# A change to a kernel

A Trainium2 kernel in raw Bass. Each change is traced through the code before it is run; then its result is given, and at the end why.

## The inputs

The reference program's inputs, by name, type and shape:

~~~text
L0_attn_x: float32 [2, 1024, 512]
L0_attn_Wq: float32 [512, 512]
L0_attn_Wk: float32 [512, 512]
L0_attn_Wv: float32 [512, 512]
L0_attn_Wg: float32 [512, 512]
L0_attn_Wo: float32 [512, 512]
L0_attn_gamma: float32 [512]
L0_attn_beta: float32 [512]
L0_ffn_base_w: float32 [512, 512]
L0_ffn_base_b: float32 [512]
L0_ffn_router_w: float32 [8, 512]
L0_ffn_router_b: float32 [8]
L0_ffn_lora_A: float32 [8, 512, 16]
L0_ffn_lora_B: float32 [8, 16, 512]
L1_attn_Wq: float32 [512, 512]
L1_attn_Wk: float32 [512, 512]
L1_attn_Wv: float32 [512, 512]
L1_attn_Wo: float32 [512, 512]
L1_attn_Wbeta: float32 [512, 16]
L1_attn_ln_w: float32 [16, 32]
L1_attn_ln_b: float32 [16, 32]
L1_attn_Wg1: float32 [512, 32]
L1_attn_Wg2: float32 [32, 512]
L1_attn_norm_w: float32 [512]
L1_ffn_gate_weight: float32 [16, 512]
L1_ffn_e_score_correction_bias: float32 [16]
L1_ffn_gate_proj: float32 [16, 352, 512]
L1_ffn_up_proj: float32 [16, 352, 512]
L1_ffn_down_proj: float32 [16, 512, 352]
L1_ffn_shared_gate_w: float32 [704, 512]
L1_ffn_shared_up_w: float32 [704, 512]
L1_ffn_shared_down_w: float32 [512, 704]
~~~

## The kernel

This version passes the check below. Parts that the changes do not touch are left out, as marked.

~~~python
from contextlib import ExitStack
import numpy as np
import concourse.bass as bass
from concourse import mybir
ALU = mybir.AluOpType
ACT = mybir.ActivationFunctionType
F32 = mybir.dt.float32
F32R = mybir.dt.float32r
U32 = mybir.dt.uint32
AX = mybir.AxisListType.X
P = 128
B, L, D, H = 2, 1024, 512, 16
DH = D // H
KC = D // P
NT = L // P
HG = P // DH
# ... lines 17 to 19 left out
TTT = 16
# ... lines 21 to 23 left out
class Counter:
    def __init__(self, nc, name, per):
        self.sem, self.per = nc.alloc_semaphore(name=name), per
    def now(self, i):
        return i * self.per + self.per
    def last(self, i):
        return i * self.per
    def part(self, i, k):
        return i * self.per + k
class Phase:
    def __init__(self, nc, name):
        self.nc, self.name, self.counters, self.stack = nc, name, [], ExitStack()
    def counter(self, name, per=1):
        s = Counter(self.nc, f"{self.name}_{name}", per)
        self.counters.append(s)
        return s
    def counters_of_two(self, name, per=1):
        return [self.counter(f"{name}{b}", per) for b in range(2)]
    def sb(self, name, shape, dt=F32):
        return self.stack.enter_context(self.nc.sbuf_tensor(f"{self.name}_{name}", shape, dt))
    def sb2(self, name, shape, dt=F32):
# ... lines 45 to 56 left out
        last = pe.matmul(out, hi(c), wlo(c), start=False, stop=stop and c == n - 1, skip_group_check=True)
# ... lines 58 to 121 left out
def gated_recurrence(nc, K, bank, a):
# ... lines 123 to 128 left out
    ph = Phase(nc, "gla")
    PJ, BK = bank[0:4], bank[4:8]
    ident = ph.sb("ident", [P, P])
# ... lines 132 to 141 left out
    QT, KT = ph.sb2("QT", [P, KC, P]), ph.sb2("KT", [P, KC, P])
# ... lines 143 to 159 left out
    zeroed = ph.counter("zeroed", 2)
    def x1_rows(i, b):
        return a["x1"][bass.ds((i * 2 + (b - 2)) * P, P), :]
    with nc.Block() as block:
# ... lines 164 to 200 left out
        def _(act):
            act.wait_ge(consts.sem, consts.now(1))
            nc.scalar.preload_act_table_set("natural_log_exp_and_others")
            with act.Fori(1, NT + 1) as i:
# ... lines 205 to 223 left out
                def turned(b):
# ... lines 225 to 228 left out
                    nc.scalar.copy(KT[b][:].rearrange("p c t -> p (c t)"), BK[3][:]).then_inc(s["KT"][b].sem, 1)
# ... lines 230 to 251 left out
        def _(dve):
            dve.wait_ge(consts.sem, consts.now(1))
            with dve.Fori(1, NT + 1) as i:
                def split_x(b):
# ... lines 256 to 259 left out
                    nc.vector.tensor_tensor(xTl[b][:], xT[b][:], xTh[b][:].bitcast(F32), ALU.subtract).then_inc(s["xl"][b].sem, 1)
                def gate(b):
                    dve.wait_ge(s["lz"][b].sem, s["lz"][b].now(i))
                    dve.wait_ge(s["x1_out"][b].sem, s["x1_out"][b].last(i))
                    nc.vector.scalar_tensor_tensor(g[b][:], PJ[0][:], 0.0, az[b][:], ALU.min, ALU.subtract).then_inc(s["g"][b].sem, 1)
# ... lines 265 to 271 left out
                def states(b):
                    for c in range(NSUB):
                        dve.wait_ge(s["kv"][b].sem, s["kv"][b].part(i, c + 1))
                        dve.wait_ge(s["Sh"][b].sem, s["Sh"][b].part(i, c + 1))
                        nc.vector.tensor_tensor(kvm[b][:], BK[2 + c % 2][:].rearrange("p (c n) -> p c n", c=KC),
                                                heads[:].unsqueeze(1).to_broadcast([P, KC, P]), ALU.mult).then_inc(s["kvm"][b].sem, 1)
                def masked(b, banks):
                    for j in range(HG):
                        dve.wait_ge(s["A"][b].sem, s["A"][b].part(i, j + 1))
                        nc.vector.tensor_tensor(Am[b][:, j], BK[banks[j]][:].rearrange("p (c n) -> p c n", c=KC),
                                                causal[:].unsqueeze(1).to_broadcast([P, KC, P]), ALU.mult).then_inc(s["Am"][b].sem, 1)
# ... lines 283 to 287 left out
                def split_y(b):
# ... lines 289 to 291 left out
                    nc.vector.tensor_tensor(yTl[b][:].rearrange("p c t -> p (c t)"), enR[b][:],
                                            yTh[b][:].bitcast(F32).rearrange("p c t -> p (c t)"), ALU.subtract).then_inc(s["yTl"][b].sem, 1)
# ... lines 294 to 319 left out
        def _(pe):
            pe.wait_ge(consts.sem, consts.now(1))
            with pe.Fori(1, NT + 1) as i:
# ... lines 323 to 359 left out
                def key_values(b):
                    pe.wait_ge(s["V"][b].sem, s["V"][b].now(i))
                    pe.wait_ge(s["KT"][b].sem, s["KT"][b].now(i))
                    pe.wait_ge(s["QT"][b].sem, s["QT"][b].now(i))
                    for c in range(NSUB):
                        if c >= 2:
                            pe.wait_ge(s["kvm"][b].sem, s["kvm"][b].part(i, c - 1))
                        for m in range(KC):
                            last = pe.matmul(BK[2 + c % 2][:, m * P:(m + 1) * P],
                                             Kr[b][c * SUB:(c + 1) * SUB, m * P:(m + 1) * P],
                                             V[b][c * SUB:(c + 1) * SUB, m * P:(m + 1) * P], start=True, stop=True,
                                             skip_group_check=True)
                        last.then_inc(s["kv"][b].sem, 1)
                def scores(b, banks, free):
                    pe.wait_ge(s["KT"][b].sem, s["KT"][b].now(i))
                    for j in range(HG):
# ... lines 376 to 379 left out
                        last.then_inc(s["A"][b].sem, 1)
# ... lines 381 to 396 left out
                def outputs(b):
                    bk = BK[(0, 1)[b]]
                    pe.wait_ge(s["Am"][b].sem, s["Am"][b].part(i, HG))
# ... lines 400 to 446 left out
def lora_and_projections(nc, K, bank, a):
# ... lines 448 to 455 left out
    ph = Phase(nc, "ffn")
    bk = [bank[0:4], bank[4:8]]
    ident = ph.sb("ident", [P, P])
# ... lines 459 to 470 left out
    te = ph.sb2("te", [P, HG, KC, DH + 1])
# ... lines 472 to 484 left out
    with nc.Block() as block:
# ... lines 486 to 488 left out
        def _(sp):
            for t, src in ((ident, K["ident"]), (base_b, a["base_b"]), (router_b, a["router_b"]), (order, K["order"]),
                           (wg2, a["Wg2"])):
                sp.dma_start(t[:], src).then_inc(consts.sem, 16)
            with sp.Fori(1, NT + 1) as i:
# ... lines 494 to 497 left out
                for b in range(2):
                    for made, buf, name in (("x2", x2, "x2"), ("q3", q3, "q3"), ("qT", qT, "qT"), ("kT", kT, "kT")):
                        sp.wait_ge(s[made][b].sem, s[made][b].now(i))
                        sp.dma_start(rows(name, i, b), buf[b][:]).then_inc(s["stored"][b].sem, 16)
                    sp.wait_ge(s["te"][b].sem, s["te"][b].now(i))
                    sp.wait_ge(s["eta2"][b].sem, s["eta2"][b].now(i))
                    sp.dma_start(rows("te", i, b), te[b][:].rearrange("p j g d -> p (j g d)")).then_inc(s["stored"][b].sem, 16)
                    sp.wait_ge(s["sg"][b].sem, s["sg"][b].now(i))
                    sp.dma_start(rows("sg", i, b), sg[b][:]).then_inc(s["stored"][b].sem, 16)
            for b in range(2):
                sp.wait_ge(s["stored"][b].sem, s["stored"][b].now(NT))
        @block.gpsimd
        def _(pool):
            ph.credit(pool)
            pool.wait_ge(consts.sem, consts.now(1))
            with pool.Fori(1, NT + 1) as i:
# ... lines 514 to 517 left out
                for b in range(2):
                    pool.wait_ge(s["eta"][b].sem, s["eta"][b].now(i))
                    sig = kw[b][:, 5].rearrange("p (g j) -> p g j", g=KC)
                    pool.wait_ge(s["stored"][b].sem, s["stored"][b].last(i))
# ... lines 522 to 524 left out
        def _(act):
            act.wait_ge(consts.sem, consts.now(1))
            with act.Fori(1, NT + 1) as i:
                def lead_x1(b):
                    act.wait_ge(s["x1T"][b].sem, s["x1T"][b].now(i))
                    nc.scalar.copy(xh[b][:].rearrange("p c t -> p (c t)"), bk[b][0][:]).then_inc(s["x1h"][b].sem, 1)
# ... lines 531 to 533 left out
                def lead_mid(b):
                    act.wait_ge(s["midT"][b].sem, s["midT"][b].now(i))
                    nc.scalar.copy(mh[b][:], bk[b][3][:, 0:P]).then_inc(s["mh"][b].sem, 1)
                def lead_x2(b):
                    act.wait_ge(s["x2T"][b].sem, s["x2T"][b].now(i))
                    nc.scalar.copy(xh[b][:].rearrange("p c t -> p (c t)"), bk[b][0][:]).then_inc(s["x2h"][b].sem, 1)
                def squares(b):
                    act.wait_ge(s["bg"][b].sem, s["bg"][b].now(i))
                    nc.scalar.copy(g1[b][:], bk[b][1][:, H:H + DH]).then_inc(s["g1"][b].sem, 1)
# ... lines 543 to 548 left out
                def silus(b):
                    act.wait_ge(s["q"][b].sem, s["q"][b].now(i))
                    act.wait_ge(s["stored"][b].sem, s["stored"][b].last(i))
                    nc.scalar.activation(q3[b][:], bk[b][2][:], ACT.Silu).then_inc(s["q3"][b].sem, 1)
                    nc.scalar.activation(kw[b][:, 5], bk[b][1][:, 0:H], ACT.Sigmoid).then_inc(s["eta"][b].sem, 1)
                def turned(b):
                    act.wait_ge(s["qTp"][b].sem, s["qTp"][b].now(i))
                    nc.scalar.copy(qT[b][:], bk[b][1][:]).then_inc(s["qT"][b].sem, 1)
                    act.wait_ge(s["kTp"][b].sem, s["kTp"][b].now(i))
                    nc.scalar.copy(kT[b][:], bk[b][2][:]).then_inc(s["kT"][b].sem, 1)
                    act.wait_ge(s["g1Tp"][b].sem, s["g1Tp"][b].now(i))
                    nc.scalar.copy(g1T[b][:], bk[b][3][0:DH, 0:P]).then_inc(s["g1T"][b].sem, 1)
# ... lines 561 to 579 left out
        def _(dve):
            dve.wait_ge(consts.sem, consts.now(1))
            with dve.Fori(1, NT + 1) as i:
                def trail_x1(b):
                    dve.wait_ge(s["x1h"][b].sem, s["x1h"][b].now(i))
                    nc.vector.tensor_tensor(xl[b][:].rearrange("p c t -> p (c t)"), bk[b][0][:],
                                            xh[b][:].bitcast(F32).rearrange("p c t -> p (c t)"), ALU.subtract).then_inc(s["x1l"][b].sem, 1)
                def step(name, b, ins):
                    ins.then_inc(s[name][b].sem, 1)
                    dve.wait_ge(s[name][b].sem, s[name][b].now(i))
                def route(b):
# ... lines 591 to 604 left out
                    nc.vector.tensor_tensor(mid[b][:].rearrange("p (e r) -> p e r", e=EXPERTS),
                                            bk[b][1][:, 0:P].rearrange("p (e r) -> p e r", e=EXPERTS),
                                            ex[b][:].unsqueeze(2).to_broadcast([P, EXPERTS, RANK]), ALU.mult).then_inc(s["mid"][b].sem, 1)
                def trail_mid(b):
                    dve.wait_ge(s["mh"][b].sem, s["mh"][b].now(i))
                    nc.vector.tensor_tensor(ml[b][:], bk[b][3][:, 0:P], mh[b][:].bitcast(F32), ALU.subtract).then_inc(s["ml"][b].sem, 1)
                def norm_x(b):
                    dve.wait_ge(s["ffn"][b].sem, s["ffn"][b].now(i))
                    dve.wait_ge(s["xb"][b].sem, s["xb"][b].now(i))
                    dve.wait_ge(s["stored"][b].sem, s["stored"][b].last(i))
# ... lines 615 to 618 left out
                def trail_x2(b):
                    dve.wait_ge(s["x2h"][b].sem, s["x2h"][b].now(i))
                    nc.vector.tensor_tensor(xl[b][:].rearrange("p c t -> p (c t)"), bk[b][0][:],
                                            xh[b][:].bitcast(F32).rearrange("p c t -> p (c t)"), ALU.subtract).then_inc(s["x2l"][b].sem, 1)
                def keys(b):
# ... lines 624 to 634 left out
                    nc.vector.tensor_tensor(te[b][:, :, :, 0:DH].rearrange("p j g d -> p g j d"), by_chunk(bk[b][0][:]),
                                            by_chunk(kn[b][:]), ALU.subtract).then_inc(s["te"][b].sem, 1)
# ... lines 637 to 649 left out
        def _(pe):
            pe.wait_ge(consts.sem, consts.now(1))
            with pe.Fori(1, NT + 1) as i:
# ... lines 653 to 666 left out
                def lora(b):
                    pe.wait_ge(s["mid"][b].sem, s["mid"][b].now(i))
                    pe.wait_ge(s["g1T"][b].sem, s["g1T"][b].last(i))
                    pe.transpose(bk[b][3][:, 0:P], mid[b][:], ident[:]).then_inc(s["midT"][b].sem, 1)
# ... lines 671 to 680 left out
                def turns(b):
# ... lines 682 to 685 left out
                    pe.transpose(bk[b][3][0:DH, 0:P], g1[b][:], ident[:]).then_inc(s["g1Tp"][b].sem, 1)
                    pe.wait_ge(s["g1T"][b].sem, s["g1T"][b].now(i))
                    pe.wait_ge(s["te"][b].sem, s["te"][b].now(i))
                    pe.matmul(bk[b][0][:], g1T[b][:], wg2[:], start=True, stop=True).then_inc(s["gt"][b].sem, 1)
                for b in range(2):
                    pe.wait_ge(s["sg"][b].sem, s["sg"][b].last(i))
                    turn(b, x1[b], bk[b][0], "x1_in", "x1T")
                ffn(0)
                ffn(1)
                lora(0)
                lora(1)
                turn(0, x2[0], bk[0][0], "x2", "x2T")
                projections(0)
                turn(1, x2[1], bk[1][0], "x2", "x2T")
                projections(1)
                turns(0)
                turns(1)
    ph.end()
    top.close()
def ttt_recurrence(nc, K, bank, a):
# ... lines 706 to 747 stand in the diff
                sp.wait_ge(s["blocks"].sem, s["blocks"].last(i))
                for b in range(B):
# ... lines 750 to 756 stand in the diff
                        src = rows.rearrange("(c t) (j e) -> j t c e", t=TTT, j=HG)[j]
                        r = b * R64 + j * TTT
                        sp.dma_start(te[r:r + TTT].rearrange("t c g e -> t c (g e)"), src).then_inc(s["te"].sem, 16)
        @block.gpsimd
# ... lines 761 to 795 stand in the diff
                    act.wait_ge(s["s2"].sem, s["s2"].part(i, n + 1))
# ... lines 797 to 803 stand in the diff
                        act.wait_ge(s["stored"].sem, s["stored"].last(i))
                    nc.scalar.copy(qh[:, n].rearrange("p b g e -> p (b g e)"), bQ[0:R64, 0:2 * P]).then_inc(s["qh"].sem, 1)
                act.wait_ge(s["qh"].sem, s["qh"].now(i))
                for b in range(B):
                    for j in range(HG):
                        rows = a["qh"][bass.ds((i * 2 + (b - 2)) * P, P), :]
                        act.dma_start(rows.rearrange("(c t) (j e) -> j t c e", t=TTT, j=HG)[j],
                                      qh[j * TTT:(j + 1) * TTT, :, b].rearrange("t c g e -> t c (g e)")).then_inc(s["stored"].sem, 16)
            act.wait_ge(s["stored"].sem, s["stored"].now(NI))
        @block.vector
        def _(dve):
            dve.wait_ge(consts.sem, consts.now(1))
            nc.vector.memset(eps[:], 1e-6).then_inc(w2_made.sem, 1)
            nc.vector.tensor_tensor(w2[:], w_row[:], w_row[:], ALU.mult).then_inc(w2_made.sem, 1)
            dve.wait_ge(w2_made.sem, 3)
            with dve.Fori(1, NI + 1) as i:
                for n in range(ST):
                    def step(name, ins):
                        ins.then_inc(s[name].sem, 1)
                        dve.wait_ge(s[name].sem, s[name].part(i, n + 1))
                    def over_e(t):
                        return t.unsqueeze(2).to_broadcast([P, G, DH])
                    kh = bH[:, 0:P].rearrange("p (g e) -> p g e", g=G)
                    dve.wait_ge(s["KH"].sem, s["KH"].part(i, n + 1))
                    step("s1", nc.vector.tensor_reduce(m[:, 0], kh, AX, ALU.add))
                    step("xc", nc.vector.scalar_tensor_tensor(c1[:], over_e(m[:, 0]), -1.0 / DH, kh, ALU.mult, ALU.add))
# ... lines 830 to 842 stand in the diff
                    step("gw", nc.vector.tensor_tensor(c3[:], c3[:], bw[:, n], ALU.add))
                    dve.wait_ge(s["hat"].sem, s["hat"].part(i, n + 1))
                    nc.vector.tensor_tensor(c2[:], c3[:], c1[:], ALU.mult).then_inc(s["p"].sem, 1)
                    nc.vector.tensor_reduce(m[:, 4], c3[:], AX, ALU.add).then_inc(s["r1"].sem, 1)
                    dve.wait_ge(s["p"].sem, s["p"].part(i, n + 1))
                    step("r2", nc.vector.tensor_reduce(m[:, 5], c2[:], AX, ALU.add))
                    dve.wait_ge(s["r1"].sem, s["r1"].part(i, n + 1))
                    nc.vector.scalar_tensor_tensor(c4[:], over_e(m[:, 4]), -1.0 / DH, c3[:], ALU.mult, ALU.add).then_inc(s["v1"].sem, 1)
                    step("q", nc.vector.tensor_tensor(c5[:], c1[:], over_e(m[:, 5]), ALU.mult))
# ... lines 852 to 905 stand in the diff
def attention_output(nc, K, bank, a):
    top = ExitStack()
    wh = top.enter_context(nc.sbuf_tensor("out_w_hi", [P, KC, D], F32R))
    wl = top.enter_context(nc.sbuf_tensor("out_w_lo", [P, KC, D], F32R))
    load_split(nc, "out_w", [(a["Wo3"], wh[:].rearrange("p c n -> p (c n)"), wl[:].rearrange("p c n -> p (c n)"))])
    ph = Phase(nc, "out")
    bk = [bank[0:4], bank[4:8]]
    ident = ph.sb("ident", [P, P])
    w_all, b_all, norm_w = ph.sb("w_all", [P, D]), ph.sb("b_all", [P, D]), ph.sb("norm_w", [P, KC])
    eps6, eps5 = ph.sb("eps6", [P, 1]), ph.sb("eps5", [P, 1])
    names = ["qh", "q3", "sg", "x2"]
    t = {n: ph.sb2(n, [P, D]) for n in names}
    xc, sq, og, oT, r, x3T = (ph.sb2(n, [P, D]) for n in ("xc", "sq", "og", "oT", "r", "x3T"))
    oh, ol = ph.sb2("oh", [P, KC, P], F32R), ph.sb2("ol", [P, KC, P], F32R)
# ... lines 920 to 922 left out
    for n, per in [("in", 16 * 4), ("s1", 1), ("xc", 1), ("sq", 1), ("s2", 1), ("sd", 1), ("rs", 1), ("hat", 1), ("ow", 1), ("ob", 1),
                   ("oq", 1), ("og", 1), ("sq2", 1), ("s3", 1), ("sd2", 1), ("rs2", 1), ("o5", 1), ("oTp", 1), ("oT", 1), ("oh", 1), ("ol", 1),
                   ("o", 1), ("r", 1), ("st", 1), ("mv", 1), ("sd3", 1), ("rs3", 1), ("x3", 1), ("x3Tp", 1), ("x3T", 1), ("stored", 32)]:
        s[n] = ph.counters_of_two(n, per)
    consts = ph.counter("consts", 16 * 4)
    epsed = ph.counter("eps", 2)
    def rows(name, i, b):
        return a[name][bass.ds((i * 2 + (b - 2)) * P, P), :]
    def by_place(v):
        return v.rearrange("p (g j e) -> p j g e", g=KC, j=HG)
    def placed(v):
        return v.rearrange("p (j g e) -> p j g e", g=KC, j=HG)
    def each_head(v):
        return v.unsqueeze(2).to_broadcast([P, H, DH])
    with nc.Block() as block:
        @block.sync
        def _(sp):
            for dst, src in ((ident, K["ident"]), (w_all, a["w_all"]), (b_all, a["b_all"]), (norm_w, a["norm_w"])):
                sp.dma_start(dst[:], src).then_inc(consts.sem, 16)
            with sp.Fori(1, NT + 1) as i:
# ... lines 943 to 947 left out
                for b in range(2):
                    sp.wait_ge(s["x3"][b].sem, s["x3"][b].now(i))
                    sp.dma_start(rows("x3", i, b), r[b][:]).then_inc(s["stored"][b].sem, 16)
                    sp.wait_ge(s["x3T"][b].sem, s["x3T"][b].now(i))
                    sp.dma_start(rows("x3T", i, b), x3T[b][:]).then_inc(s["stored"][b].sem, 16)
            for b in range(2):
                sp.wait_ge(s["stored"][b].sem, s["stored"][b].now(NT))
        @block.gpsimd
        def _(pool):
# ... lines 957 to 960 left out
            with pool.Fori(1, NT + 1) as i:
                for b in range(2):
                    def step(name, ins):
                        ins.then_inc(s[name][b].sem, 1)
                        pool.wait_ge(s[name][b].sem, s[name][b].now(i))
# ... lines 966 to 970 left out
                    nc.gpsimd.tensor_tensor(by_place(og[b][:]), placed(xc[b][:]), by_place(t["sg"][b][:]), ALU.mult).then_inc(s["og"][b].sem, 1)
        @block.scalar
        def _(act):
            act.wait_ge(consts.sem, consts.now(1))
            act.wait_ge(epsed.sem, epsed.now(1))
            with act.Fori(1, NT + 1) as i:
                def square(b, src, got, made):
                    act.wait_ge(s[got][b].sem, s[got][b].now(i))
                    nc.scalar.activation(sq[b][:], src[b][:], ACT.Square).then_inc(s[made][b].sem, 1)
# ... lines 980 to 991 left out
                def turned(b):
                    act.wait_ge(s["x3Tp"][b].sem, s["x3Tp"][b].now(i))
                    act.wait_ge(s["stored"][b].sem, s["stored"][b].last(i))
                    nc.scalar.copy(x3T[b][:], bk[b][2][:]).then_inc(s["x3T"][b].sem, 1)
# ... lines 996 to 1008 left out
        def _(dve):
            dve.wait_ge(consts.sem, consts.now(1))
            with dve.Fori(1, NT + 1) as i:
                def step(name, b, ins):
                    ins.then_inc(s[name][b].sem, 1)
                    dve.wait_ge(s[name][b].sem, s[name][b].now(i))
# ... lines 1015 to 1018 left out
                    step("xc", b, nc.vector.scalar_tensor_tensor(heads_of(xc[b][:]), each_head(w[b][:, 0]), -1.0 / DH,
                                                                 heads_of(t["qh"][b][:]), ALU.mult, ALU.add))
                def unit(b):
# ... lines 1022 to 1025 left out
                    nc.vector.tensor_tensor(heads_of(xc[b][:]), heads_of(xc[b][:]), each_head(w[b][:, 3]), ALU.mult).then_inc(s["hat"][b].sem, 1)
# ... lines 1027 to 1032 left out
                def split(b):
                    dve.wait_ge(s["oT"][b].sem, s["oT"][b].now(i))
                    step("oh", b, nc.vector.tensor_copy(oh[b][:].rearrange("p c t -> p (c t)"), oT[b][:]))
                    nc.vector.tensor_tensor(ol[b][:].rearrange("p c t -> p (c t)"), oT[b][:],
                                            oh[b][:].bitcast(F32).rearrange("p c t -> p (c t)"), ALU.subtract).then_inc(s["ol"][b].sem, 1)
                def norm(b):
                    dve.wait_ge(s["o"][b].sem, s["o"][b].now(i))
                    dve.wait_ge(s["stored"][b].sem, s["stored"][b].last(i))
# ... lines 1041 to 1046 left out
                    nc.vector.tensor_scalar(r[b][:], r[b][:], mv[b][:, 0:1], mv[b][:, 3:4], ALU.subtract, ALU.mult).then_inc(s["x3"][b].sem, 1)
# ... lines 1048 to 1070 left out
def route(nc, K, bank, a, comb, xh, xl):
    N = B * NT
    ph = Phase(nc, "route")
# ... lines 1074 to 1082 left out
    with nc.Block() as block:
        @block.sync
        def _(sp):
            for dst, src in ((gf, a["gate_w"]), (bias, a["gate_b"]), (low4, K["low4"]), (low16, K["low16"])):
                sp.dma_start(dst[:], src).then_inc(landed, 16)
        @block.scalar
        def _(act):
            act.wait_ge(logits, 1)
            nc.scalar.activation(sc[:].rearrange("p n e -> p (n e)"), bank[0][:, 0:N * MOE_E], ACT.Sigmoid).then_inc(scored, 1)
# ... lines 1092 to 1099 left out
        def _(dve):
# ... lines 1101 to 1109 left out
            nc.vector.tensor_tensor(gl[:].rearrange(flat), gf[:], gh[:].bitcast(F32).rearrange(flat), ALU.subtract).then_inc(trail, 1)
# ... lines 1111 to 1118 left out
            def ranked(vals, m, lower):
                shape = [P, N, m, m]
                others, own = vals.unsqueeze(2).to_broadcast(shape), vals.unsqueeze(3).to_broadcast(shape)
# ... lines 1122 to 1146 left out
def experts(nc, K, bank, a):
    N, NE, NB = B * NT, MOE_E + 2, 4
# ... lines 1149 to 1156 left out
    ph = Phase(nc, "moe")
# ... lines 1158 to 1167 left out
    with nc.Block() as block:
# ... lines 1169 to 1188 left out
        def _(act):
            with act.Fori(1, NE + 1) as i:
                act.wait_ge(s["gu_in"].sem, s["gu_in"].now(i))
                act.wait_ge(s["gu"].sem, s["gu"].part(i, 0))
                nc.scalar.copy(guh[:].rearrange("p a c n -> p (a c n)"), guf[:]).then_inc(s["guh"].sem, 1)
                for k, blk, c, o, m in hidden():
                    act.wait_ge(s["gu"].sem, s["gu"].part(i, k + 1))
                    act.wait_ge(s["il"].sem, s["il"].part(i, k - 1))
                    nc.scalar.activation(sil[k % 2][0:m], bank[2 * (k % 3)][0:m, :], ACT.Silu).then_inc(s["sil"].sem, 1)
                    act.wait_ge(s["prod"].sem, s["prod"].part(i, k + 1))
                    act.wait_ge(s["dn"].sem, s["dn"].part(i, 0))
                    nc.scalar.copy(ih[0:m, c, blk * TB:(blk + 1) * TB], sil[k % 2][0:m]).then_inc(s["ih"].sem, 1)
                    if k == 1:
                        act.wait_ge(s["dn_in"].sem, s["dn_in"].now(i))
                        nc.scalar.copy(dnh[:].rearrange("p c n -> p (c n)"), dnf[:]).then_inc(s["dnh"].sem, 1)
        @block.vector
        def _(dve):
            dve.wait_ge(s["acc_in"].sem, s["acc_in"].now(1))
            with dve.Fori(1, NE + 1) as i:
                dve.wait_ge(s["guh"].sem, s["guh"].now(i))
                nc.vector.tensor_tensor(gul[:].rearrange("p a c n -> p (a c n)"), guf[:],
                                        guh[:].bitcast(F32).rearrange("p a c n -> p (a c n)"), ALU.subtract).then_inc(s["gul"].sem, 1)
                for k, blk, c, o, m in hidden():
                    dve.wait_ge(s["sil"].sem, s["sil"].part(i, k + 1))
                    nc.vector.tensor_tensor(sil[k % 2][0:m], sil[k % 2][0:m], bank[2 * (k % 3) + 1][0:m, :], ALU.mult).then_inc(s["prod"].sem, 1)
                    dve.wait_ge(s["ih"].sem, s["ih"].part(i, k + 1))
                    nc.vector.tensor_tensor(il[0:m, c, blk * TB:(blk + 1) * TB], sil[k % 2][0:m],
                                            ih[0:m, c, blk * TB:(blk + 1) * TB].bitcast(F32), ALU.subtract).then_inc(s["il"].sem, 1)
                    if k == 1:
                        dve.wait_ge(s["dnh"].sem, s["dnh"].now(i))
                        nc.vector.tensor_tensor(dnl[:].rearrange("p c n -> p (c n)"), dnf[:],
                                                dnh[:].bitcast(F32).rearrange("p c n -> p (c n)"), ALU.subtract).then_inc(s["dnl"].sem, 1)
# ... lines 1221 to 1227 left out
        def _(pe):
            with pe.Fori(1, NE + 1) as i:
# ... lines 1230 to 1237 left out
                for n in range(N):
# ... lines 1239 to 1241 left out
                    for c, (o, m) in enumerate(ICH):
                        last = exact3(pe, bank[6 + n % 2][:], lambda q: ih[0:m, c, t], lambda q: il[0:m, c, t],
# ... lines 1244 to 1248 left out
    stats, root, inv, done, stored = (nc.alloc_semaphore(name=f"last_{n}") for n in ("stats", "root", "inv", "done", "stored"))
    with nc.Block() as block:
        @block.vector
        def _(dve):
# ... lines 1253 to 1261 left out
            for n in range(N):
                nc.vector.tensor_scalar(acc[:, n], acc[:, n], mv[:, n, 0:1], rs[:, 1, n:n + 1], ALU.subtract, ALU.mult).then_inc(done, 1)
# ... lines 1264 to 1268 left out
        def _(sp):
            for n in range(N):
                sp.wait_ge(done, n + 1)
                i, b = n // B, n % B
                sp.dma_start(a["out"][b, i * P:(i + 1) * P, :], acc[:, n]).then_inc(stored, 16)
            sp.wait_ge(stored, 16 * N)
    ph.stack.close()
    top.close()
def shape_constants():
    tok = np.arange(P)
    sub, mid = tok // SUB, (tok // SUB) * SUB + SUB // 2 - 1
    src, dst = tok[:, None], tok[None, :]
    same = sub[:, None] == sub[None, :]
    m = mid[None, :]
    cum = same * (((src > m) & (src <= dst)) * 1.0 - ((src > dst) & (src <= m)) * 1.0)
    edges = [-1, *(np.arange(NSUB) * SUB + SUB // 2 - 1), P - 1]
    sel = np.stack([(tok > lo) & (tok <= hi) for lo, hi in zip(edges[:-1], edges[1:])], 1)
    return {
        "ident": np.eye(P),
        "cum": cum,
# ... lines 1289 to 1295 stand in the diff
        "order": np.broadcast_to(np.arange(EXPERTS), (P, EXPERTS)),
        "heads": (tok[:, None] // DH) == (tok[None, :] // DH),
    }
def by_feature(w):
    n = w.shape[0] // P
    return np.ascontiguousarray(w.reshape(n, P, -1).transpose(1, 0, 2).reshape(P, -1))
def layout(x):
    x = {k: np.asarray(v) for k, v in x.items()}
    tok = x["L0_attn_x"].reshape(B, NT, P, D).transpose(1, 0, 2, 3)
    a = {"x": tok.reshape(-1, D)}
    a["xT"] = tok.reshape(NT, B, P, KC, P).transpose(0, 1, 4, 3, 2).reshape(-1, D)
    for n in ("Wq", "Wk", "Wv", "Wg", "Wo"):
        a[n] = by_feature(x[f"L0_attn_{n}"].T)
    for n in ("gamma", "beta"):
        a[n] = x[f"L0_attn_{n}"].reshape(KC, P).T
    def on_all(v):
        return np.broadcast_to(v, (P, v.size))
    a["base"] = by_feature(x["L0_ffn_base_w"].T)
    a["base_b"], a["router_b"] = on_all(x["L0_ffn_base_b"]), on_all(x["L0_ffn_router_b"])
    a["AR"] = by_feature(np.concatenate([x["L0_ffn_lora_A"].transpose(1, 0, 2).reshape(D, -1), x["L0_ffn_router_w"].T], 1))
# ... lines 1316 to 1319 left out
    a["BG"] = by_feature(np.concatenate([x["L1_attn_Wbeta"], x["L1_attn_Wg1"]], 1))
    a["Wg2"] = x["L1_attn_Wg2"]
    for n in ("ln_w", "ln_b"):
        v = x[f"L1_attn_{n}"].reshape(KC, HG, DH).transpose(1, 0, 2).reshape(1, HG, 1, KC * DH)
        a[n] = np.broadcast_to(v, (B, HG, TTT, KC * DH)).reshape(P, KC * DH)
    for n in ("w", "b"):
        a[n + "_all"] = on_all(x["L1_attn_ln_" + n].reshape(KC, HG, DH).transpose(1, 0, 2).reshape(-1))
    a["gate_w"], a["gate_b"] = by_feature(x["L1_ffn_gate_weight"].T), on_all(x["L1_ffn_e_score_correction_bias"])
    f = "L1_ffn_"
    gu = [np.concatenate([x[f + n], x[f + "shared_" + m].reshape(2, MOE_I, D)]) for n, m in (("gate_proj", "gate_w"), ("up_proj", "up_w"))]
    gu = np.stack(gu, 1).reshape(-1, 2, MOE_I, KC, P)
    a["GU"] = gu.transpose(0, 4, 1, 3, 2).reshape(-1, 2 * KC * MOE_I)
    dn = np.concatenate([x[f + "down_proj"], x[f + "shared_down_w"].reshape(D, 2, MOE_I).transpose(1, 0, 2)]).transpose(0, 2, 1)
    dn = np.pad(dn, ((0, 0), (0, 3 * P - MOE_I), (0, 0))).reshape(-1, 3, P, D)
    a["DN"] = dn.transpose(0, 2, 1, 3).reshape(-1, 3 * D)
    a["norm_w"] = x["L1_attn_norm_w"].reshape(KC, P).T
    a = {k: np.ascontiguousarray(v) for k, v in a.items()}
    a.update({k: np.ascontiguousarray(v.astype(np.float32)) for k, v in shape_constants().items()})
    return a
def build(nc, a, out):
    N = B * L
    for name, cols in (("x1", D), ("x2", D), ("q3", D), ("qT", D), ("kT", D), ("te", H * (DH + 1)), ("sg", D), ("qh", D),
# ... lines 1342 to 1344 left out
    with ExitStack() as ctx:
        bank = [ctx.enter_context(nc.psum_tensor(f"bank{k}", [P, D], F32)) for k in range(8)]
# ... lines 1347 to 1361 left out
~~~

## The check

Each version is built for the chip and then run in the instruction-level simulator with its race detector on. The run must end, and the outputs must be finite and agree with the reference within bounds. A version can fail by a data race, a semaphore race, a deadlock, NaN or inf, wrong values, a read of memory that it has not written, or a refusal by the build. The simulator fills memory that was never written with NaN and refuses most reads of bytes that still belong to an earlier tile.

## Change 1, to the kernel above

~~~diff
--- before.py
+++ after.py
@@ -706,42 +706,44 @@
     ST, NI = NCH, NT
     HALF = ST // 2
     ph = Phase(nc, "ttt")
-    bS, bH, bQ, bA, bK = bank[0], bank[1], bank[2], bank[3], bank[4]
+    bS, bH, bQ, bA, bK, bC = bank[0:6]
     G = KC
     R64 = HG * TTT
     ident = ph.sb("ident", [P, P])
     tri = ph.sb("tri", [P, R64])
     w_row, b_row, w2 = ph.sb("w_row", [P, G, DH]), ph.sb("b_row", [P, G, DH]), ph.sb("w2", [P, G, DH])
-    nseq, own = ph.sb("nseq", [P, 2]), ph.sb("own", [P, HG])
+    seq, own = ph.sb("seq", [P, 2]), ph.sb("own", [P, HG])
     zero = ph.sb("zero", [P, 2 * P])
     cK, cQ = ph.sb("cK", [P, B, G, ST * TTT]), ph.sb("cQ", [P, B, G, ST * TTT])
     te = ph.sb("te", [P, ST, G, DH + 1])
     bw = ph.sb("bw", [P, ST, G, DH])
-    etab = ph.sb("etab", [P, ST * G, 2])
+    neta = ph.sb("neta", [P, ST, G])
     KB = [ph.sb(f"KB{r}", [P, G, B, HG, TTT]) for r in range(ST)]
     QB = [ph.sb(f"QB{r}", [P, G, B, HG, TTT]) for r in range(ST)]
     S = ph.sb("S", [P, G, B, DH])
     kb = ph.sb("kb", [P, G, P])
     am = ph.sb("am", [P, G, R64])
-    u = ph.sb("u", [P, G, B, DH])
+    u = ph.sb("u", [P, G, DH])
+    ub = ph.sb("ub", [P, G, B, DH])
+    cross = ph.sb("cross", [P, G, P])
     qh = ph.sb("qh", [R64, ST, B, G, DH])
     c1, c2, c3, c4, c5, c6 = (ph.sb(f"c{k}", [P, G, DH]) for k in range(6))
     eps = ph.sb("eps", [P, 1])
     m = ph.sb("m", [P, 8, G])
-    re = ph.sb("re", [P, G, 2])
+    re = ph.sb("re", [P, G])
     s = {n: ph.counter(n, per) for n, per in
-         [("cK", 16 * 4), ("te", 16 * 8), ("bw1", 2), ("bw", 2), ("etab", 2), ("blocks", ST), ("S", ST), ("KH", ST), ("QS", ST),
+         [("cK", 16 * 4), ("te", 16 * 8), ("bw1", 2), ("bw", 2), ("neta", 2), ("blocks", ST), ("S", ST), ("KH", ST), ("QS", ST),
           ("A", ST), ("KT", ST), ("kb", ST), ("am", ST), ("s1", ST), ("xc", ST), ("sq", ST), ("s2", ST), ("sd", ST), ("rs", ST),
           ("re", ST), ("xw", ST), ("hat", ST), ("t", ST), ("gw", ST), ("r1", ST), ("p", ST), ("r2", ST), ("v1", ST), ("q", ST),
-          ("v2", ST), ("u", ST), ("SU", ST), ("AU", ST), ("qh", ST), ("stored", 16 * 8)]}
+          ("v2", ST), ("u", ST), ("ub", ST), ("KK", ST), ("cross", ST), ("KS", ST), ("SU", ST), ("AU", ST), ("qh", ST), ("stored", 16 * 8)]}
     consts = ph.counter("consts", 16 * 6)
-    zeroed = ph.counter("zeroed")
+    zeroed = ph.counter("zeroed", 2)
     w2_made = ph.counter("w2", 1)
     s0_made = ph.counter("s0", 1)
     with nc.Block() as block:
         @block.sync
         def _(sp):
-            for t, src in ((ident, K["ident"]), (tri, K["tri"]), (w_row, a["ln_w"]), (b_row, a["ln_b"]), (nseq, K["nseq"]),
+            for t, src in ((ident, K["ident"]), (tri, K["tri"]), (w_row, a["ln_w"]), (b_row, a["ln_b"]), (seq, K["seq"]),
                            (own, K["own"])):
                 sp.dma_start(t[:] if len(t.shape) < 3 else t[:].rearrange("p g d -> p (g d)"), src).then_inc(consts.sem, 16)
             with sp.Fori(1, NI + 1) as i:
@@ -750,7 +752,7 @@
                     for dst, name in ((cK, "kT"), (cQ, "qT")):
                         sp.dma_start(dst[:, b].rearrange("p g t -> p (g t)"), a[name][bass.ds((i * 2 + (b - 2)) * P, P), :]).then_inc(s["cK"].sem, 16)
                 sp.wait_ge(s["bw"].sem, s["bw"].last(i))
-                sp.wait_ge(s["etab"].sem, s["etab"].last(i))
+                sp.wait_ge(s["neta"].sem, s["neta"].last(i))
                 for b in range(B):
                     for j in range(HG):
                         rows = a["te"][bass.ds((i * 2 + (b - 2)) * P, P), :]
@@ -761,35 +763,42 @@
         def _(pool):
             ph.credit(pool)
             nc.gpsimd.memset(zero[:], 0.0).then_inc(zeroed.sem, 1)
+            nc.gpsimd.memset(cross[:], 0.0).then_inc(zeroed.sem, 1)
+            pool.wait_ge(zeroed.sem, zeroed.now(1))
             pool.wait_ge(consts.sem, consts.now(1))
+            def spread(n):
+                for b in range(B):
+                    for src, dst in ((cK, KB[n]), (cQ, QB[n])):
+                        shape = [P, G, HG, TTT]
+                        last = nc.gpsimd.tensor_tensor(
+                            dst[:, :, b], src[:, b, :, n * TTT:(n + 1) * TTT].unsqueeze(2).to_broadcast(shape),
+                            own[:].unsqueeze(1).unsqueeze(3).to_broadcast(shape), ALU.mult)
+                last.then_inc(s["blocks"].sem, 1)
             with pool.Fori(1, NI + 1) as i:
                 pool.wait_ge(s["te"].sem, s["te"].now(i))
                 for f in range(2):
                     pool.wait_ge(s["re"].sem, s["re"].part(i, (f + 1) * HALF - ST))
                     pool.wait_ge(s["gw"].sem, s["gw"].part(i, (f + 1) * HALF - ST))
-                    c, cg = slice(f * HALF, (f + 1) * HALF), slice(f * HALF * G, (f + 1) * HALF * G)
+                    c = slice(f * HALF, (f + 1) * HALF)
                     nc.gpsimd.tensor_tensor(bw[:, c], b_row[:].unsqueeze(1).to_broadcast([P, HALF, G, DH]), te[:, c, :, 0:DH],
                                             ALU.subtract).then_inc(s["bw1"].sem, 1)
-                    nc.gpsimd.tensor_tensor(etab[:, cg], te[:, c, :, DH].rearrange("p c g -> p (c g)").unsqueeze(2).to_broadcast([P, HALF * G, 2]),
-                                            nseq[:].unsqueeze(1).to_broadcast([P, HALF * G, 2]), ALU.mult).then_inc(s["etab"].sem, 1)
+                    nc.gpsimd.tensor_tensor(neta[:, c], zero[:, 0:HALF * G].rearrange("p (c g) -> p c g", g=G), te[:, c, :, DH],
+                                            ALU.subtract).then_inc(s["neta"].sem, 1)
                     pool.wait_ge(s["bw1"].sem, s["bw1"].part(i, f + 1))
                     nc.gpsimd.tensor_tensor(bw[:, c], bw[:, c], w_row[:].unsqueeze(1).to_broadcast([P, HALF, G, DH]),
                                             ALU.mult).then_inc(s["bw"].sem, 1)
                 pool.wait_ge(s["cK"].sem, s["cK"].now(i))
                 for n in range(ST):
-                    pool.wait_ge(s["A"].sem, s["A"].part(i, n + 1 - ST))
-                    for b in range(B):
-                        for src, dst in ((cK, KB[n]), (cQ, QB[n])):
-                            shape = [P, G, HG, TTT]
-                            last = nc.gpsimd.tensor_tensor(
-                                dst[:, :, b], src[:, b, :, n * TTT:(n + 1) * TTT].unsqueeze(2).to_broadcast(shape),
-                                own[:].unsqueeze(1).unsqueeze(3).to_broadcast(shape), ALU.mult)
-                    last.then_inc(s["blocks"].sem, 1)
+                    pool.wait_ge(s["KK"].sem, s["KK"].part(i, n + 1 - ST))
+                    spread(n)
+            pool.wait_ge(s["KK"].sem, s["KK"].part(NI + 1, 1 - ST))
+            spread(0)
         @block.scalar
         def _(act):
             act.wait_ge(consts.sem, consts.now(1))
             act.wait_ge(s0_made.sem, s0_made.now(1))
             act.wait_ge(w2_made.sem, 3)
+            act.wait_ge(zeroed.sem, zeroed.now(1))
             nc.scalar.copy(S[:].rearrange("p g b e -> p (g b e)"), bS[:, 0:2 * P]).then_inc(s["S"].sem, 1)
             with act.Fori(1, NI + 1) as i:
                 for n in range(ST):
@@ -797,7 +806,15 @@
                     nc.scalar.activation(m[:, 2], m[:, 1], ACT.Sqrt, scale=1.0 / DH, bias=eps[:, 0:1]).then_inc(s["sd"].sem, 1)
                     act.wait_ge(s["KT"].sem, s["KT"].part(i, n + 1))
                     nc.scalar.copy(kb[:].rearrange("p g n -> p (g n)"), bK[:]).then_inc(s["kb"].sem, 1)
+                    act.wait_ge(s["KK"].sem, s["KK"].part(i, n + 1))
+                    act.wait_ge(s["KH"].sem, s["KH"].part(i, n + 1))
+                    for b in range(B):
+                        r = slice(b * R64, (b + 1) * R64)
+                        last = nc.scalar.copy(cross[r, :, r], bC[r, :].rearrange("p (g n) -> p g n", g=G)[:, :, r])
+                    last.then_inc(s["cross"].sem, 1)
                     act.wait_ge(s["SU"].sem, s["SU"].part(i, n + 1))
+                    act.wait_ge(s["QS"].sem, s["QS"].part(i, n + 1))
+                    act.wait_ge(s["KS"].sem, s["KS"].part(i, n + 1))
                     nc.scalar.copy(S[:].rearrange("p g b e -> p (g b e)"), bS[:, 0:2 * P]).then_inc(s["S"].sem, 1)
                     act.wait_ge(s["AU"].sem, s["AU"].part(i, n + 1))
                     if n == 0:
@@ -830,13 +847,16 @@
                     step("sq", nc.vector.tensor_tensor(c2[:], c1[:], c1[:], ALU.mult))
                     step("s2", nc.vector.tensor_reduce(m[:, 1], c2[:], AX, ALU.add))
                     nc.vector.tensor_tensor(c3[:], c1[:], w2[:], ALU.mult).then_inc(s["xw"].sem, 1)
+                    dve.wait_ge(s["AU"].sem, s["AU"].part(i, n))
+                    dve.wait_ge(s["A"].sem, s["A"].part(i, n + 1))
+                    nc.vector.tensor_tensor(am[:], bA[:, 0:2 * P].rearrange("p (g n) -> p g n", g=G),
+                                            tri[:].unsqueeze(1).to_broadcast([P, G, R64]), ALU.mult).then_inc(s["am"].sem, 1)
                     dve.wait_ge(s["sd"].sem, s["sd"].part(i, n + 1))
                     step("rs", nc.vector.reciprocal(m[:, 3], m[:, 2]))
                     if n % HALF == 0:
-                        dve.wait_ge(s["etab"].sem, s["etab"].part(i, n // HALF + 1))
+                        dve.wait_ge(s["neta"].sem, s["neta"].part(i, n // HALF + 1))
                         dve.wait_ge(s["bw"].sem, s["bw"].part(i, n // HALF + 1))
-                    nc.vector.tensor_tensor(re[:], m[:, 3].unsqueeze(2).to_broadcast([P, G, 2]), etab[:, n * G:(n + 1) * G, :],
-                                            ALU.mult).then_inc(s["re"].sem, 1)
+                    nc.vector.tensor_tensor(re[:], m[:, 3], neta[:, n], ALU.mult).then_inc(s["re"].sem, 1)
                     nc.vector.tensor_tensor(c1[:], c1[:], over_e(m[:, 3]), ALU.mult).then_inc(s["hat"].sem, 1)
                     dve.wait_ge(s["xw"].sem, s["xw"].part(i, n + 1))
                     step("t", nc.vector.tensor_tensor(c3[:], c3[:], over_e(m[:, 3]), ALU.mult))
@@ -852,54 +872,71 @@
                     dve.wait_ge(s["v1"].sem, s["v1"].part(i, n + 1))
                     step("v2", nc.vector.scalar_tensor_tensor(c6[:], c5[:], -1.0 / DH, c4[:], ALU.mult, ALU.add))
                     dve.wait_ge(s["re"].sem, s["re"].part(i, n + 1))
+                    dve.wait_ge(s["SU"].sem, s["SU"].part(i, n))
                     dve.wait_ge(s["AU"].sem, s["AU"].part(i, n))
-                    nc.vector.tensor_tensor(u[:], c6[:].unsqueeze(2).to_broadcast([P, G, B, DH]),
-                                            re[:].unsqueeze(3).to_broadcast([P, G, B, DH]), ALU.mult).then_inc(s["u"].sem, 1)
-                    dve.wait_ge(s["A"].sem, s["A"].part(i, n + 1))
-                    nc.vector.tensor_tensor(am[:], bA[:, 0:2 * P].rearrange("p (g n) -> p g n", g=G),
-                                            tri[:].unsqueeze(1).to_broadcast([P, G, R64]), ALU.mult).then_inc(s["am"].sem, 1)
+                    step("u", nc.vector.tensor_tensor(u[:], c6[:], over_e(re[:]), ALU.mult))
+                    nc.vector.tensor_tensor(ub[:], u[:].unsqueeze(2).to_broadcast([P, G, B, DH]),
+                                            seq[:].unsqueeze(1).unsqueeze(3).to_broadcast([P, G, B, DH]), ALU.mult).then_inc(s["ub"].sem, 1)
         @block.tensor
         def _(pe):
             pe.wait_ge(consts.sem, consts.now(1))
             pe.wait_ge(zeroed.sem, zeroed.now(1))
             pe.matmul(bS[:, 0:2 * P], zero[:, 0:P], zero[:], start=True, stop=False, skip_group_check=True).then_inc(s0_made.sem, 1)
+            def keys_times_state(n):
+                for g in range(G):
+                    for b in range(B):
+                        last = pe.matmul(bH[b * R64:(b + 1) * R64, g * DH:(g + 1) * DH], KB[n][:, g, b].rearrange("p j t -> p (j t)"),
+                                         S[:, g, b, :], start=(g == 0), stop=False, skip_group_check=True)
+                return last
+            pe.wait_ge(s["blocks"].sem, s["blocks"].part(1, 1))
+            pe.wait_ge(s["S"].sem, s["S"].part(1, 1))
+            keys_times_state(0)
+            pe.matmul(bH[:, 0:P], zero[:, 0:P], zero[:, 0:P], start=False, stop=True, skip_group_check=True).then_inc(s["KH"].sem, 1)
             with pe.Fori(1, NI + 1) as i:
                 for n in range(ST):
                     KBf = KB[n][:].rearrange("p g b j t -> p g b (j t)")
                     QBf = QB[n][:].rearrange("p g b j t -> p g b (j t)")
-                    pe.wait_ge(s["blocks"].sem, s["blocks"].part(i, n + 1))
+                    both = "p g b j t -> p g (b j t)"
                     pe.wait_ge(s["S"].sem, s["S"].part(i, n + 1))
-                    pe.wait_ge(s["xc"].sem, s["xc"].part(i, n))
-                    for g in range(G):
-                        for b in range(B):
-                            last = pe.matmul(bH[b * R64:(b + 1) * R64, g * DH:(g + 1) * DH], KBf[:, g, b, :], S[:, g, b, :],
-                                             start=True, stop=True, skip_group_check=True)
-                    last.then_inc(s["KH"].sem, 1)
                     pe.wait_ge(s["qh"].sem, s["qh"].part(i, n))
                     for g in range(G):
                         for b in range(B):
                             last = pe.matmul(bQ[0:R64, (b * G + g) * DH:(b * G + g + 1) * DH], QBf[:, g, b, :], S[:, g, b, :],
                                              start=(g == 0 and b == 0), stop=False, skip_group_check=True)
                     last.then_inc(s["QS"].sem, 1)
-                    pe.wait_ge(s["kb"].sem, s["kb"].part(i, n))
-                    for g in range(G):
-                        last = pe.transpose(bK[:, g * P:(g + 1) * P], KB[n][:, g].rearrange("p b j t -> p (b j t)"), ident[:])
-                    last.then_inc(s["KT"].sem, 1)
+                    pe.wait_ge(s["xc"].sem, s["xc"].part(i, n + 1))
+                    pe.wait_ge(s["blocks"].sem, s["blocks"].part(i, n + 2))
+                    keys_times_state((n + 1) % ST).then_inc(s["KS"].sem, 1)
                     pe.wait_ge(s["am"].sem, s["am"].part(i, n))
                     for g in range(G):
                         for b in range(B):
                             last = pe.matmul(bA[b * R64:(b + 1) * R64, g * R64:(g + 1) * R64], KBf[:, g, b, :], QBf[:, g, b, :],
                                              start=True, stop=True, skip_group_check=True)
                     last.then_inc(s["A"].sem, 1)
+                    pe.wait_ge(s["kb"].sem, s["kb"].part(i, n))
+                    for g in range(G):
+                        last = pe.transpose(bK[:, g * P:(g + 1) * P], KB[n][:].rearrange(both)[:, g], ident[:])
+                    last.then_inc(s["KT"].sem, 1)
+                    pe.wait_ge(s["cross"].sem, s["cross"].part(i, n))
+                    for g in range(G):
+                        last = pe.matmul(bC[:, g * P:(g + 1) * P], KB[n][:].rearrange(both)[:, g],
+                                         KB[(n + 1) % ST][:].rearrange(both)[:, g], start=True, stop=True, skip_group_check=True)
+                    last.then_inc(s["KK"].sem, 1)
                     pe.wait_ge(s["u"].sem, s["u"].part(i, n + 1))
+                    pe.wait_ge(s["cross"].sem, s["cross"].part(i, n + 1))
+                    for g in range(G):
+                        last = pe.matmul(bH[:, g * DH:(g + 1) * DH], cross[:, g, :], u[:, g, :], start=False, stop=True, skip_group_check=True)
+                    last.then_inc(s["KH"].sem, 1)
+                    pe.wait_ge(s["ub"].sem, s["ub"].part(i, n + 1))
                     pe.wait_ge(s["kb"].sem, s["kb"].part(i, n + 1))
                     for g in range(G):
-                        last = pe.matmul(bS[:, g * B * DH:(g + 1) * B * DH], kb[:, g, :], u[:, g].rearrange("p b e -> p (b e)"),
+                        last = pe.matmul(bS[:, g * B * DH:(g + 1) * B * DH], kb[:, g, :], ub[:, g].rearrange("p b e -> p (b e)"),
                                          start=False, stop=False, skip_group_check=True)
                     last.then_inc(s["SU"].sem, 1)
                     pe.wait_ge(s["am"].sem, s["am"].part(i, n + 1))
                     for g in range(G):
-                        last = pe.matmul(bQ[0:R64, 0:2 * P].rearrange("p (b g e) -> p g b e", b=B, g=G)[:, g], am[:, g, :], u[:, g].rearrange("p b e -> p (b e)"),
+                        last = pe.matmul(bQ[0:R64, 0:2 * P].rearrange("p (b g e) -> p g b e", b=B, g=G)[:, g], am[:, g, :],
+                                         ub[:, g].rearrange("p b e -> p (b e)"),
                                          start=False, stop=(g == G - 1), skip_group_check=True)
                     last.then_inc(s["AU"].sem, 1)
     ph.end()
@@ -1289,7 +1326,7 @@
         "sel": sel,
         "causal": same & (src <= dst),
         "tri": ((tok[:, None] // TTT) % HG == tok[None, :HG * TTT] // TTT) & (tok[:, None] % TTT <= tok[None, :HG * TTT] % TTT),
-        "nseq": -((tok[:, None] // (HG * TTT)) == np.arange(2)[None, :]).astype(np.float32),
+        "seq": tok[:, None] // (HG * TTT) == np.arange(2)[None, :],
         "low4": np.broadcast_to(np.tri(MOE_G, k=-1).reshape(1, -1), (P, MOE_G ** 2)),
         "low16": np.broadcast_to(np.tri(MOE_E, k=-1).reshape(1, -1), (P, MOE_E ** 2)),
         "own": tok[:, None] // DH == np.arange(HG)[None, :],
~~~

### Trace

1. The hunks in order.
 - Setup: `bC` takes `bank[5]`. `seq` replaces `nseq`, `neta` replaces `etab`, and `re` and `u` shrink. `ub` and `cross` are new. Counters `ub`, `KK`, `cross`, `KS` and `neta` appear, and `zeroed` gets per 2.
 - Sync: loads `seq`, and waits on `neta` where it waited on `etab`.
 - Pool: memsets `cross`, gains `spread(n)`, makes `neta`, waits on `KK` instead of `A`, and runs one more `spread(0)` after the loop.
 - Scalar: waits on `zeroed`, copies the diagonal blocks of `bC` to `cross`, and waits on `QS` and `KS` before the copy of S.
 - Vector: `am` moves ahead of the `sd` wait, `re` is made from `neta`, and `u` is followed by `ub`.
 - Tensor: `keys_times_state` runs one chunk ahead into `bH`, and `cross` corrects it. `KK` goes into `bC`.
 - Constants: `seq` is positive.

2. Numbers. `cK` holds `ST * TTT` tokens per row, loaded from rows of 128, so ST = 8, HALF = 4, NI = 8, G = 4, R64 = 64. For the credit: `consts` has per 96 and gets six DMAs of 16, yet `consts.now(1)` is 192. `w2_made` has per 1 and two increments, yet the wait is for 3. So `ph.credit(pool)` raises each counter by its per. `zeroed.now(1)` = 4 is the credit 2 plus two memsets, which closes. A counter with per 8 starts at 8, and `part(1, k)` is 8 + k, the k-th event.

3. Is the algebra right? `keys_times_state(n+1)` leaves K(n+1)·S(n) in `bH`. `bC` is KB[n]ᵀ·KB[n+1], indexed [source, destination], and `cross` as stationary operand gives its transpose times `u`, which is K(n+1)·K(n)ᵀ·u(n). The sum is K(n+1)·S(n+1). `own` zeroes foreign heads and the memset zeroes foreign batches. The sign moves from `nseq` to `neta` = 0 − eta. The values close.

4. Are the accumulation bits of `bH` right? `start=(g == 0)` runs once for each b. Rows 0–63 are two quadrants and rows 64–127 the other two. The Trainium skill's PSUM page says that the clear covers the bank in the written quadrants only, so b = 1 does not disturb b = 0. Columns for g = 1 to 3 find clear bits and overwrite. The `cross` matmuls with `start=False` then find set bits and add. The prologue's zero matmul adds 0. This closes.

5. Who may overwrite what, at a middle trip n = 3?
 - `bH`: vector reads it in `s1` and `xc`; tensor waits `xc.part(i, n + 1)` before rewriting it.
 - `bC`: tensor waits `cross.part(i, n)`, the scalar copies of the trip before.
 - `cross`: KH has one prologue event, so `KH.part(i, n + 1)` is the correction matmul of trip n−1, the last reader.
 - S: scalar waits `SU`, `QS` and `KS`, which cover all its readers.
 - `u` and `ub`: vector waits `SU.part(i, n)` and `AU.part(i, n)`.
 - `am`: written after `AU.part(i, n)`, and `bA` is rewritten only after `am.part(i, n)`.
 - KB[n] and QB[n]: `KK` of trip n follows the other reads of them on tensor, and matmuls complete in order by the TensorE page.
 No race shows.

6. First trips for progress. Tensor before the loop waits `blocks` ≥ 9 and `S` ≥ 9. Pool's first `f` loop needs `re.part(1, -4)` = 4 and `re.part(1, 0)` = 8, both met by the credit. It then spreads blocks 0 to 7, needing `KK.part(1, n - 7)` ≤ 8. `blocks` reaches 16. At i = 1, n = 0 tensor needs `blocks.part(1, 2)` = 10, which comes. Trips 0 to 6 need at most `part(1, 8)` = 16, which also comes.

7. Last trip of the tile, i = 1, n = 7. `pe.wait_ge(s["blocks"].sem, s["blocks"].part(i, n + 2))` is `part(1, 9)` = 17. Pool gives only 16 in its first iteration, so the 17th is `spread(0)` of pool's iteration i = 2. What stands in front of it on pool?
 - `te.now(2)` and `cK.now(2)`: sync waits `blocks.last(2)` = 16, `bw.last(2)` = 4 and `neta.last(2)` = 4, all reached. These arrive.
 - f = 0: `re.part(2, -4)` = 12, met after trip 3; `gw` likewise.
 - f = 1: `re.part(2, 0)` = 16, the credit 8 plus eight `re` events. The eighth belongs to i = 1, n = 7. `gw.part(2, 0)` = 16 asks for trip 7 too.
 These waits precede the loop that calls `spread(0)`, and a wait holds pool's program.

8. Can vector make `re` of i = 1, n = 7 while tensor stands at that wait? KH for trip 7 came in trip 6, so `s1`, `xc`, `sq`, `s2` and `xw` go through. Next on vector is the moved block: `dve.wait_ge(s["A"].sem, s["A"].part(i, n + 1))`, value `part(1, 8)` = 16, before `sd`, `rs` and `re`. The eighth `A` is incremented by tensor's `last.then_inc(s["A"].sem, 1)`, which stands after `keys_times_state((n + 1) % ST)` and hence after the `blocks` wait for 17. `A` is therefore at 15.

9. The cycle is closed. Tensor waits for `blocks` 17 from pool. Pool waits for `re` 16 from vector. Vector waits for `A` 16 from tensor, which is behind tensor's own wait. Could another producer break it? After the credit, `blocks` is incremented only in `spread`, and the extra `spread(0)` is after pool's whole loop. `re` has one producer line and `A` one. Before the change tensor asked only for `part(i, n + 1)`, at most 16 here, and `am` came after `u`, so neither edge existed.

10. Remaining places. `neta` subtracts a strided view of `te` from `zero` with equal shapes [128, 4, 4], in SBUF on pool, which is legal. The scalar copies read PSUM and write SBUF from partitions 0 and 64 on both sides. `zero` is filled before pool reads it, through the added `zeroed` wait. `bC` is 512 fp32 columns, one bank. Nothing here fails earlier.

11. Weighing: values, bits and overwrites close through trip 6. At the first tile's last chunk the three-way wait holds on every schedule, since each edge is a program-order position plus an exact count. The forecast is a hang in the eighth chunk of the first tile.

Verdict before the run: it deadlocks (chance of passing: 3 in 100).

### Result

The version deadlocked.

~~~text
DeadlockException: Deadlock detected!
simulate(): machine quiescent with 47 timeline(s) still parked — deadlock:
  core 0 I-2001: parked on SemWait { wait: SyncWait { sync_type: semaphore, id: 119, ant_name: Some("ttt_re"), wait_mode: sem_ge_reg, wait_value: None, wait_reg: Some("Pool_tmp_1986") }, receive_overhead_ns: 8 }
  core 0 I-2206: parked on SemWait { wait: SyncWait { sync_type: semaphore, id: 110, ant_name: Some("ttt_KT"), wait_mode: sem_ge_reg, wait_value: None, wait_reg: Some("Activation_tmp_2201") }, receive_overhead_ns: 8 }
  core 0 I-2616: parked on SemWait { wait: SyncWait { sync_type: semaphore, id: 109, ant_name: Some("ttt_A"), wait_mode: sem_ge_reg, wait_value: None, wait_reg: Some("DVE_tmp_2602") }, receive_overhead_ns: 7 }
  core 0 I-3093: parked on SemWait { wait: SyncWait { sync_type: semaphore, id: 105, ant_name: Some("ttt_blocks"), wait_mode: sem_ge_reg, wait_value: None, wait_reg: Some("PE_tmp_3090") }, receive_overhead_ns: 29 }
[cut]
~~~

## Trying a fix

Steps 7 to 9 found this cycle: pool parked on `ttt_re`, vector on `ttt_A`, tensor on `ttt_blocks`; scalar's `ttt_KT` follows behind tensor. The `A` matmuls must precede tensor's `blocks` wait, which keeps the early `am` and the lookahead.

~~~diff
--- before.py
+++ after.py
@@ -905,7 +905,4 @@
                                              start=(g == 0 and b == 0), stop=False, skip_group_check=True)
                     last.then_inc(s["QS"].sem, 1)
-                    pe.wait_ge(s["xc"].sem, s["xc"].part(i, n + 1))
-                    pe.wait_ge(s["blocks"].sem, s["blocks"].part(i, n + 2))
-                    keys_times_state((n + 1) % ST).then_inc(s["KS"].sem, 1)
                     pe.wait_ge(s["am"].sem, s["am"].part(i, n))
                     for g in range(G):
@@ -914,4 +911,7 @@
                                              start=True, stop=True, skip_group_check=True)
                     last.then_inc(s["A"].sem, 1)
+                    pe.wait_ge(s["xc"].sem, s["xc"].part(i, n + 1))
+                    pe.wait_ge(s["blocks"].sem, s["blocks"].part(i, n + 2))
+                    keys_times_state((n + 1) % ST).then_inc(s["KS"].sem, 1)
                     pe.wait_ge(s["kb"].sem, s["kb"].part(i, n))
                     for g in range(G):
~~~

At trip 7 `A` reaches 16 without block 17, so vector makes `am`, `re` and `gw`, pool passes its `f` loop and `spread(0)` releases tensor. The moved matmuls read only `KB[n]` and `QB[n]`, already covered, and write `bA` after the previous `am`. The final `spread(0)` supplies `blocks` 73 for the last trip. The remaining risk is a race or a wrong value in later tiles that the hang hid; the counts traced there close. Chance of passing: 88 in 100.

The patched version passed the check.

The run confirms that `A` ahead of the `blocks` wait ends the deadlock in every tile; the patched version was not run on a chip. The patch cures the fault and keeps the lookahead and the early `am`, but `keys_times_state` for the next chunk now follows the `A` matmuls. "The `A` matmuls must precede" is too strong: moving the `am` block behind `ub` would also break the cycle, at the cost of the early `am`.

## Why change 1 failed

The rule comes from the code: a wait holds back every later increment in its engine's program, so a ring of engines, each waiting in front of the increment that the next one needs, cannot move. Before the change, tensor's `blocks` wait never reached into pool's next pass. A chip would hang too; the Trainium skill's page on debugging hangs lists unsatisfiable semaphore waits as a cause (not run).

The trace in hindsight. The forecast of a hang and its three-way cycle was right; the message names the semaphores but no counts, so the eighth chunk rests on the trace's counting. Steps 7 and 8 decided it and hold. Step 2 rested on left-out lines: ST = 8 was inferred from the 128-token rows, since `NCH` is not printed, and the credit of one per was inferred from `consts.now(1)` = 192 and the `w2_made` wait for 3. The hang on the predicted semaphores agrees with both. The trace did not say that scalar would park on `ttt_KT`; that is a consequence and changes nothing. The findings on accumulation bits, `bC` and `cross` in steps 3 to 5 are consistent with the patched version, which only moves the call of `keys_times_state` with its two waits behind the `A` matmuls, and passes.

To carry over. When an engine is made to work one chunk ahead across a loop's back edge, list every wait that the producer meets at the top of its next pass, and check that none needs a result that the waiting engine still has to release.
